# A change to a kernel

A Trainium2 kernel in Tile for eight cores. Each change is traced through the code before it is run; then its result is given, and at the end why.

## The inputs

From the reference program:

~~~python
kernel_name = 'mk_adaln_d1_jaxref_r8_e971c3'
~~~

The reference program's inputs, by name, type and shape, before any split over the cores:

~~~text
L0_attn_x: bfloat16 [1, 2048, 256]
L0_attn_w_qa: bfloat16 [256, 96]
L0_attn_q_a_norm_w: bfloat16 [96]
L0_attn_w_qb: bfloat16 [96, 3072]
L0_attn_w_kva: bfloat16 [256, 128]
L0_attn_kv_a_norm_w: bfloat16 [64]
L0_attn_w_kvb: bfloat16 [64, 4096]
L0_attn_w_o: bfloat16 [2048, 256]
L0_ffn_w_gate: bfloat16 [256, 8]
L0_ffn_wi_0: bfloat16 [8, 256, 128]
L0_ffn_wi_1: bfloat16 [8, 256, 128]
L0_ffn_wo: bfloat16 [8, 128, 256]
L0_c: bfloat16 [1, 256]
L0_wmod: bfloat16 [256, 1536]
~~~

## The kernel

This version passes the check below.

~~~python
from itertools import islice
import numpy as np
import ml_dtypes
import concourse.bass as bass
from concourse import mybir
BF = mybir.dt.bfloat16
F32 = mybir.dt.float32
ALU = mybir.AluOpType
ACTF = mybir.ActivationFunctionType
GROUPS = [list(range(8))]
S, D, H, NB = 2048, 256, 16, 16
QL, KL, DN, DR = 96, 64, 128, 64
SCALE = 1.0 / np.sqrt(192.0)
def input_shard_spec():
    ax = ("core_a", "core_b", "hbm")
    return {
        "L0_attn_w_qb": (None, ax),
        "L0_attn_w_kvb": (None, ax),
        "L0_attn_w_o": (ax, None),
    }
def _tables():
    inv = (1.0 / (10000.0 ** (np.arange(0, DR, 2, dtype=np.float32) / DR))).astype(np.float32)
    fr = np.outer(np.arange(S, dtype=np.float32), inv)
    emb = np.concatenate((fr, fr), -1)
    cos, sin = np.cos(emb), np.sin(emb)
    tok = np.concatenate((cos, sin), -1).reshape(2, 8, 8, 16, 128)
    tok = tok.transpose(2, 1, 3, 0, 4).reshape(8, 128, 2, 128)
    tra = np.stack((cos.T, sin.T), 1).reshape(DR, 2, 4, 512).transpose(2, 0, 1, 3)
    tra = np.concatenate((tra, tra), 1)
    con = np.zeros((128, 11, 128), np.float32)
    con[:, 0] = np.eye(128)
    con[:, 1] = np.triu(np.ones((128, 128)))
    con[:, 2] = -1e30 * np.tril(np.ones((128, 128)), -1)
    for e in range(8):
        con[e, 3 + e, :] = 1.0
    b = ml_dtypes.bfloat16
    return tok.astype(b), tra.astype(b), con.astype(b)
def kernel(tc, ins, outs):
    nc = tc.nc
    out = outs[0][0]
    x = ins["L0_attn_x"][0]
    tok_np, tra_np, con_np = _tables()
    tok_d = nc.inline_tensor(tok_np, name="tok_tab")
    tra_d = nc.inline_tensor(tra_np, name="tra_tab")
    con_d = nc.inline_tensor(con_np, name="con_tab")
    with tc.sbuf_pool(name="w", bufs=1) as wp, tc.sbuf_pool(name="a", bufs=2) as ap_, \
            tc.psum_pool(name="ps", bufs=1) as pp:
        def wt(shape, dt=BF, name=None):
            return wp.tile(shape, dt, name=name)
        def mm_ps(shape, dt=F32):
            return pp.tile(shape, dt, name="mm", tag="mm", bufs=2)
        pid = nc.sync.partition_id()
        xv = x.rearrange("(b r p) d -> r b p d", r=8, p=16)
        idt = wt([128, 3, 128], name="idt")
        esel = wt([128, 8, 128], name="esel")
        xt = [wt([128, D], name=f"xt{j}") for j in range(2)]
        cs = wt([128, 2, 128], name="cs")
        cT = wt([128, 2], name="cT")
        wmA = wt([128, 2, 512], name="wmA")
        wmB = wt([128, 2, 1024], name="wmB")
        wcat = wt([128, 2, 288], name="wcat")
        wqb = wt([QL, 384], name="wqb")
        wkvb = wt([KL, 512], name="wkvb")
        wo_a = wt([128, 2, 256], name="wo_a")
        wqn_b = wt([QL, 1], name="wqn_b")
        wkn_b = wt([KL, 1], name="wkn_b")
        wqn = wt([QL, 1], F32, name="wqn")
        wkn = wt([128, 1], F32, name="wkn")
        tra = [wt([128, 2, 512], name=f"tra{j}") for j in range(4)]
        wg = wt([128, 2, 8], name="wg")
        wi0 = [wt([128, 8, 128], name=f"wi0{k}") for k in range(2)]
        wi1 = [wt([128, 8, 128], name=f"wi1{k}") for k in range(2)]
        wo = wt([128, 8, 256], name="wo")
        wm = ins["L0_wmod"][:, :].rearrange("(k p) n -> p k n", p=128)
        nc.scalar.dma_start(out=cT[:], in_=ins["L0_c"][0].rearrange("(k p) -> p k", p=128))
        nc.scalar.dma_start(out=wmA[:], in_=wm[:, :, 0:512])
        nc.sync.dma_start(out=xt[0][:], in_=xv[bass.ds(pid, 1), 0:8])
        nc.sync.dma_start(out=idt[:], in_=con_d[:, 0:3, :])
        nc.sync.dma_start(out=wcat[:, :, 96:224], in_=ins["L0_attn_w_kva"][:, :].rearrange("(k p) n -> p k n", p=128))
        nc.sync.dma_start(out=wcat[:, :, 0:96], in_=ins["L0_attn_w_qa"][:, :].rearrange("(k p) n -> p k n", p=128))
        nc.sync.dma_start(out=xt[1][:], in_=xv[bass.ds(pid, 1), 8:16])
        nc.sync.dma_start(out=cs[:], in_=tok_d[bass.ds(pid, 1)].rearrange("o p j d -> (o p) j d"))
        nc.gpsimd.dma_start(out=wqn_b[:], in_=ins["L0_attn_q_a_norm_w"][:].rearrange("(p o) -> p o", o=1))
        nc.gpsimd.dma_start(out=wkn_b[:], in_=ins["L0_attn_kv_a_norm_w"][:].rearrange("(p o) -> p o", o=1))
        nc.sync.dma_start(out=wqb[:], in_=ins["L0_attn_w_qb"][:, :])
        nc.sync.dma_start(out=wkvb[:], in_=ins["L0_attn_w_kvb"][:, :])
        nc.sync.dma_start(out=tra[0][:], in_=tra_d[0])
        nc.sync.dma_start(out=tra[1][:], in_=tra_d[1])
        nc.sync.dma_start(out=wmB[:], in_=wm[:, :, 512:1536])
        nc.sync.dma_start(out=wo_a[:], in_=ins["L0_attn_w_o"][:, :].rearrange("(h p) n -> p h n", p=128))
        def after(dma, dep):
            tc.add_manual_dep(dma.ins, dep.ins.name,
                              mybir.DependencyInfo(mybir.DependencyClass.Sync, mybir.DependencyReason.DATA),
                              reason="bulk load after the gather's operands")
        bulk = [
            (tra[2][:], tra_d[2]),
            (wo[:], ins["L0_ffn_wo"][:, :, :].rearrange("e p n -> p e n")),
            (tra[3][:], tra_d[3]),
            (wg[:], ins["L0_ffn_w_gate"][:, :].rearrange("(k p) n -> p k n", p=128)),
            (wi0[0][:], ins["L0_ffn_wi_0"][:, 0:128, :].rearrange("e p m -> p e m")),
            (wi0[1][:], ins["L0_ffn_wi_0"][:, 128:256, :].rearrange("e p m -> p e m")),
            (wi1[0][:], ins["L0_ffn_wi_1"][:, 0:128, :].rearrange("e p m -> p e m")),
            (wi1[1][:], ins["L0_ffn_wi_1"][:, 128:256, :].rearrange("e p m -> p e m")),
            (esel[:], con_d[:, 3:11, :]),
        ]
        def load_after(dep):
            if bulk:
                dst, src = bulk.pop(0)
                after(nc.sync.dma_start(out=dst, in_=src), dep)
        ident = idt[:, 0]
        tri = idt[:, 1]
        nhalf = wt([128, 2], F32, name="nhalf")
        nc.gpsimd.memset(nhalf[:], -0.5)
        th = wt([128, 2], F32, name="th")
        sc2 = wt([128, 2], F32, name="sc2")
        sc = wt([128, 2], name="sc")
        def silu_c():
            nc.scalar.activation(out=th[:], in_=cT[:], func=ACTF.Tanh, scale=0.5)
            nc.vector.scalar_tensor_tensor(out=sc2[:], in0=th[:], scalar=1.0, in1=cT[:], op0=ALU.add, op1=ALU.mult)
            nc.vector.tensor_scalar(out=sc[:], in0=sc2[:], scalar1=0.5, scalar2=None, op0=ALU.mult)
        mod = wt([128, 8], F32, name="mod")
        def modcols(wm_, col0, dst):
            ps = mm_ps([128, 4])
            for m in range(4):
                for k in range(2):
                    nc.tensor.matmul(ps[:, m:m + 1], wm_[:, k, col0 + 128 * m:col0 + 128 * m + 128], sc[:, k:k + 1],
                                     start=(k == 0), stop=(k == 1))
            nc.vector.tensor_copy(out=mod[:, dst:dst + 2], in_=ps[:, 0:2])
            nc.vector.tensor_scalar(out=mod[:, dst + 2:dst + 4], in0=ps[:, 2:4], scalar1=1.0, scalar2=None, op0=ALU.add)
        def rot_cols(dst, src, n):
            d = dst.rearrange("p k (i two) -> p k i two", two=2)
            s = src.rearrange("p k (i two) -> p k i two", two=2)
            nc.gpsimd.tensor_scalar(out=d[:, :, :, 0], in0=s[:, :, :, 1], scalar1=-1.0, scalar2=0.0, op0=ALU.mult, op1=ALU.add)
            nc.gpsimd.tensor_copy(out=d[:, :, :, 1], in_=s[:, :, :, 0])
        def ln_stats(src, sl, tag):
            st = ap_.tile([128, 6], F32, name="st" + tag)
            nc.vector.bn_stats(out=st[sl], in_=src[sl])
            mv = ap_.tile([128, 2], F32, name="mv" + tag)
            nc.vector.bn_aggr(out=mv[sl], in_=st[sl])
            rs = ap_.tile([128, 1], F32, name="rs" + tag)
            nc.gpsimd.tensor_scalar(out=rs[sl], in0=mv[sl, 1:2], scalar1=1e-5, scalar2=None, op0=ALU.add)
            nc.gpsimd.tensor_tensor(out=rs[sl], in0=rs[sl], in1=nhalf[sl, 0:1], op=ALU.pow)
            return mv, rs
        def ln_apply(src, stats, mi, sl, hT, psum, tag, split, mid=None):
            mv, rs = stats
            xn = ap_.tile([128, 256], BF, name="xn" + tag)
            nc.vector.tensor_scalar(out=xn[sl], in0=src[sl], scalar1=mv[sl, 0:1], scalar2=rs[sl], op0=ALU.subtract, op1=ALU.mult)
            if mid:
                mid()
            for k in range(2):
                ps = psum([128, 128], BF)
                nc.tensor.transpose(ps[:, sl], xn[sl, 128 * k:128 * k + 128], idt[sl, 0, sl])
                if k and split:
                    nc.scalar.activation(out=hT[k][:, sl], in_=ps[:, sl], func=ACTF.Identity, scale=mod[:, mi + 3:mi + 4],
                                         bias=mod[:, mi + 1:mi + 2])
                else:
                    nc.vector.tensor_scalar(out=hT[k][:, sl], in0=ps[:, sl], scalar1=mod[:, mi + 2 + k:mi + 3 + k],
                                            scalar2=mod[:, mi + k:mi + k + 1], op0=ALU.mult, op1=ALU.add)
        kq = [wt([128, 8, 128], name=f"kq{i}") for i in range(4)]
        va = [wt([128, 8, 72], name=f"va{j}") for j in range(2)]
        wvo_all = wt([128, 8, 256], name="wvo_all")
        ya = [wt([128, n, 256], name=f"ya{n}{k}") for k, n in enumerate((8, 8))]
        o_in = [wt([128, 8, 128], name=f"oin{g}") for g in range(2)]
        mine = [wt([128, 2, 128], name=f"mine{j}") for j in range(2)]
        kt = [wt([128, 128], name=f"kt{j}") for j in range(2)]
        kT = [wt([128, 4, 8, 16], name=f"kT{i}") for i in range(4)]
        wn = wt([96, 128], name="wn")
        wc = wt([96, 2, 64], name="wc")
        wr = wt([96, 2, 64], name="wr")
        def big(shape, dt=F32):
            return pp.tile(shape, dt, name="s", tag="s", bufs=4)
        def warm(n):
            ps = big([128, 512])
            for _ in range(n):
                nc.tensor.matmul(ps[:], ident, tra[0][:, 0], start=True, stop=True)
        def p1_a(j):
            return ln_stats(xt[j], slice(0, 128), "p")
        def p1_b(j, stats, mid=None):
            hT = [ap_.tile([128, 128], BF, name=f"hT{k}p") for k in range(2)]
            ln_apply(xt[j], stats, 0, slice(0, 128), hT, mm_ps, "p", True, mid)
            return hT
        def p1_c(j, hT):
            y = big([128, 288])
            for k in range(2):
                nc.tensor.matmul(y[:], hT[k][:], wcat[:, k], start=(k == 0), stop=(k == 1))
            ss = ap_.tile([128, 2], F32, name="ss")
            junk = ap_.tile([128, 96], F32, name="junk")
            nc.scalar.activation(out=junk[:], in_=y[:, 0:96], func=ACTF.Square, scale=float(96 ** -0.5), accum_out=ss[:, 0:1])
            nc.scalar.activation(out=junk[:, 0:64], in_=y[:, 96:160], func=ACTF.Square, scale=0.125, accum_out=ss[:, 1:2])
            kr = ap_.tile([128, 128], F32, name="kr")
            nc.vector.tensor_tensor(out=kr[:], in0=y[:, 160:288], in1=cs[:, j], op=ALU.mult)
            nc.vector.tensor_tensor(out=kt[j][:, 64:128], in0=kr[:, 0:64], in1=kr[:, 64:128], op=ALU.add)
            return y, ss
        def p1_r(ss):
            rr = ap_.tile([128, 2], F32, name="rr")
            nc.gpsimd.tensor_scalar(out=rr[:], in0=ss[:], scalar1=1e-6, scalar2=None, op0=ALU.add)
            nc.gpsimd.tensor_tensor(out=rr[:], in0=rr[:], in1=nhalf[:, 0:2], op=ALU.pow)
            return rr
        def p1_d(j, y, rr):
            qn = ap_.tile([128, 96], BF, name="qn")
            nc.vector.tensor_scalar(out=kt[j][:, 0:64], in0=y[:, 96:160], scalar1=rr[:, 1:2], scalar2=None, op0=ALU.mult)
            nc.scalar.activation(out=qn[:], in_=y[:, 0:96], func=ACTF.Copy, scale=rr[:, 0:1])
            return qn
        def p1_e(j, qn):
            psk, psq = big([128, 2, 64], BF), big([128, 2, 64], BF)
            nc.tensor.transpose(psk[:].rearrange("p c n -> p (c n)"), kt[j][:], ident)
            nc.tensor.transpose(psq[0:96].rearrange("p c n -> p (c n)"), qn[:], ident)
            nc.vector.tensor_scalar(out=mine[j][:, :, 0:64], in0=psk[:], scalar1=wkn[:], scalar2=None, op0=ALU.mult)
            nc.scalar.activation(out=mine[j][0:96, :, 64:128], in_=psq[0:96], func=ACTF.Copy, scale=wqn[:])
        cc, sems = None, []
        def send(dst, src, **pat):
            sem = sems.pop(0)
            inc = cc.remote_dma_broadcast_einops(dst, src, remote_sem=sem, **pat)
            cc.wait_inc(sem, inc, acquire=[dst])
        def gather_v(j):
            send(va[j][:, :, 0:64], kt[j][:, 0:64], repeat="R (b p) l -> S (R p) b l", sizes=dict(p=16))
        def gather_kq(j, m):
            send(kq[2 * j + m][:], mine[j][:, m], repeat="R p f -> S p R f")
        def kview(i):
            return kq[i][:, :, 0:64].rearrange("q r (b p) -> q b r p", p=16)
        def absorb_T():
            ps = mm_ps([128, 4, 128], BF)
            for h in range(2):
                nc.tensor.transpose(ps[:, h, 0:96], wqb[:, 192 * h:192 * h + 128], idt[0:96, 0, 0:96])
                nc.tensor.transpose(ps[:, 2 + h, 0:64], wkvb[:, 256 * h:256 * h + 128], idt[0:64, 0, 0:64])
                nc.tensor.transpose(ps[:, 2 + h, 64:128], wkvb[:, 256 * h + 128:256 * h + 256], idt[0:64, 0, 0:64])
            wT = wt([128, 4, 128], name="wT")
            nc.scalar.copy(out=wT[:, 0:2, 0:96], in_=ps[:, 0:2, 0:96])
            nc.scalar.copy(out=wT[:, 2:4], in_=ps[:, 2:4])
            return wT
        def absorb_mm():
            ps = mm_ps([128, 2, 64])
            for h in range(2):
                nc.tensor.matmul(ps[0:96, h], wT[:, h, 0:96], wT[:, 2 + h, 0:64], start=True, stop=True)
            nc.scalar.copy(out=wn[:], in_=ps[0:96].rearrange("p h n -> p (h n)"))
        wog = wt([128, 8, 256], name="wog")
        ga = wt([128, 256], F32, name="ga")
        gb = wt([128, 256], F32, name="gb")
        scb = wt([128, 2, 128], name="scb")
        wkn2 = wt([128, 1], F32, name="wkn2")
        wvo = wt([128, 256], name="wvo")
        def modrow(g, col0):
            ps = mm_ps([128, 256])
            for k in range(2):
                nc.tensor.matmul(ps[:], scb[:, k], wmB[:, k, col0:col0 + 256], start=(k == 0), stop=(k == 1))
            sg = ap_.tile([128, 256], F32, name="sg")
            mg = ap_.tile([128, 256], F32, name="mg")
            nc.vector.tensor_scalar(out=sg[:], in0=ps[:], scalar1=0.0, scalar2=0.5, op0=ALU.is_ge, op1=ALU.subtract)
            nc.vector.tensor_tensor(out=mg[:], in0=ps[:], in1=sg[:], op=ALU.mult)
            nc.vector.scalar_tensor_tensor(out=g[:], in0=mg[:], scalar=0.125, in1=sg[:], op0=ALU.max, op1=ALU.mult)
        def value_out():
            modrow(ga, 0)
            yield
            ps = mm_ps([128, 256])
            for h in range(2):
                nc.tensor.matmul(ps[64 * h:64 * h + 64], wT[:, 2 + h, 64:128], wo_a[:, h], start=True, stop=True)
            nc.vector.scalar_tensor_tensor(out=wvo[:], in0=ps[:], scalar=wkn2[:], in1=ga[:], op0=ALU.mult, op1=ALU.mult)
            send(wvo_all[:], wvo[:], repeat="R p f -> S p R f")
            yield
        def ffn_weights():
            modrow(gb, 768)
            modcols(wmB, 256, 4)
            yield
            for e in range(8):
                nc.gpsimd.tensor_tensor(out=wog[:, e], in0=wo[:, e], in1=gb[:], op=ALU.mult)
        qts = {}
        rcs = wt([128, 4, 2, 4, 1], F32, name="rcs")
        def qproj(i):
            qa = kq[i][0:96, :, 64:128].rearrange("q r (b p) -> q b r p", p=16)
            qt = ap_.tile([128, 2, 512], BF, name="qt")
            qts[i] = qt
            t = []
            for k, w in enumerate((wc, wr)):
                ps = mm_ps([128, 512])
                nc.tensor.matmul(ps[:], w[:].rearrange("p h n -> p (h n)"), qa, start=True, stop=True)
                t_ = ap_.tile([128, 512], BF, name=f"t{k}")
                nc.vector.tensor_tensor(out=t_[:], in0=ps[:], in1=tra[i][:, k], op=ALU.mult)
                t.append(t_)
            yield
            pn = mm_ps([128, 512])
            nc.tensor.matmul(pn[:], wn[:], qa, start=True, stop=True)
            for h in range(2):
                if i < 2:
                    nc.scalar.copy(out=qt[0:64, h], in_=pn[64 * h:64 * h + 64])
                else:
                    nc.vector.tensor_copy(out=qt[0:64, h], in_=pn[64 * h:64 * h + 64])
                nc.vector.tensor_tensor(out=qt[64:128, h], in0=t[0][64 * h:64 * h + 64], in1=t[1][64 * h:64 * h + 64], op=ALU.add)
            yield
        okn = wt([1, 8], F32, name="okn")
        def count_safe():
            f = ap_.tile([128, 32], F32, name="f")
            r = rcs[:].rearrange("p i h s o -> p (i h s o)")
            nc.vector.tensor_scalar(out=f[:], in0=r, scalar1=float(np.exp(-60.0)), scalar2=None, op0=ALU.is_ge)
            f2 = ap_.tile([128, 32], F32, name="f2")
            cnt = ap_.tile([128, 1], F32, name="cnt")
            nc.vector.scalar_tensor_tensor(out=f2[:], in0=r, scalar=float(np.exp(50.0)), in1=f[:], op0=ALU.is_le,
                                           op1=ALU.mult, accum_out=cnt[:])
            cntb = ap_.tile([128, 1], BF, name="cntb")
            nc.vector.tensor_copy(out=cntb[:], in_=cnt[:])
            return cntb
        def share_safe(cntb):
            ps = mm_ps([1, 1])
            nc.tensor.matmul(ps[:], cntb[:], ones[:], start=True, stop=True)
            mine_ok = wt([1, 1], F32, name="mine_ok")
            nc.vector.tensor_copy(out=mine_ok[:], in_=ps[:])
            send(okn[:], mine_ok[:], repeat="R p f -> S p (R f)")
        def unsafe_flag():
            tot = ap_.tile([1, 1], F32, name="tot")
            nc.vector.reduce_sum(out=tot[:], in_=okn[:], axis=mybir.AxisListType.X)
            flag = wt([1, 1], mybir.dt.int32, name="flag")
            nc.vector.tensor_scalar(out=flag[:], in0=tot[:], scalar1=float(8 * 128 * 32), scalar2=None, op0=ALU.is_lt)
            return flag
        def exact(i):
            qt = qts[i]
            mx = ap_.tile([128, 8], F32, name="mx")
            for h in range(2):
                for sb in range(4):
                    part = ap_.tile([128, 4], F32, name="part")
                    for c in range(i + 1):
                        nk = 512 if c < i else 128 * sb + 128
                        ps = big([128, 512])
                        nc.tensor.matmul(ps[:, 0:nk], qt[:, h, 128 * sb:128 * sb + 128],
                                         kT[c][:].rearrange("q b r p -> q (b r p)")[:, 0:nk], start=True, stop=c < i)
                        if c == i:
                            nc.tensor.matmul(ps[:, 128 * sb:nk], idt[:, 2], ident, start=False, stop=True)
                        nc.vector.reduce_max(out=part[:, c:c + 1], in_=ps[:, 0:nk], axis=mybir.AxisListType.X)
                    nc.vector.reduce_max(out=mx[:, 4 * h + sb:4 * h + sb + 1], in_=part[:, 0:i + 1], axis=mybir.AxisListType.X)
            ng = ap_.tile([128, 8], BF, name="ng")
            nc.vector.tensor_scalar(out=ng[:], in0=mx[:], scalar1=-1.0, scalar2=None, op0=ALU.mult)
            ps = mm_ps([8, 128], BF)
            nc.tensor.transpose(ps[:], ng[:], ident)
            ngT = ap_.tile([8, 128], BF, name="ngT")
            nc.vector.tensor_copy(out=ngT[:], in_=ps[:])
            o = pp.tile([128, 2, 512], F32, name="o")
            ot = o[:, :, 0:260].rearrange("p h (s l) -> p h s l", l=65)
            for kb in range(4 * i + 4):
                j, b = divmod(kb, 8)
                r = max(0, kb - 4 * i)
                q0 = 128 * r
                kTb = kT[kb // 4][:, kb % 4].rearrange("q r p -> q (r p)")
                p = ap_.tile([128, 2, 512], BF, name="p", bufs=5)
                for h in range(2):
                    s = big([128, 512])
                    nc.tensor.matmul(s[:, q0:512], kTb, qt[:, h, q0:512], start=True, stop=False)
                    if kb >= 4 * i:
                        nc.tensor.matmul(s[:, q0:q0 + 128], ident, idt[:, 2], start=False, stop=False)
                    for sb in range(r, 4):
                        nc.tensor.matmul(s[:, 128 * sb:128 * sb + 128], esel[0:8, 4 * h + sb], ngT[:], start=False, stop=sb == 3)
                    nc.scalar.activation(out=p[:, h, q0:512], in_=s[:, q0:512], func=ACTF.Exp, scale=float(SCALE))
                for h in range(2):
                    for sb in range(r, 4):
                        nc.tensor.matmul(ot[:, h, sb], p[:, h, 128 * sb:128 * sb + 128], va[j][:, b, 0:65],
                                         start=(kb == 0 and sb == 0), stop=(kb == 4 * i + sb), skip_group_check=True)
            on = ap_.tile([128, 4, 128], BF, name="on")
            rc = rcs[:, i]
            nc.vector.reciprocal(out=rc, in_=ot[:, :, :, 64:65])
            nc.vector.tensor_tensor(out=on[:].rearrange("p s (h l) -> p h s l", h=2), in0=ot[:, :, :, 0:64],
                                    in1=rc.broadcast_to([128, 2, 4, 64]), op=ALU.mult)
            dst = o_in[i // 2][64 * (i % 2):64 * (i % 2) + 64]
            send(dst, on[:], rearrange="R (S p) b l -> S (b p) R l", sizes=dict(p=16))
        def attention():
            todo, o = [], {}
            def mask(i, kb, p):
                if i > 1 and kb >= 4 * i:
                    q0 = 128 * (kb - 4 * i)
                    nc.vector.tensor_tensor(out=p[:, :, q0:q0 + 128], in0=p[:, :, q0:q0 + 128],
                                            in1=idt[:, 1:2].broadcast_to([128, 2, 128]), op=ALU.mult)
            def av(i, kb, p):
                j, b = divmod(kb, 8)
                if kb == 0:
                    o[0] = pp.tile([128, 2, 512], F32, name="o")
                    o[1] = ap_.tile([128, 4, 128], BF, name="on")
                ot = o[0][:, :, 0:260].rearrange("p h (s l) -> p h s l", l=65)
                for h in range(2):
                    for sb in range(max(0, kb - 4 * i), 4):
                        nc.tensor.matmul(ot[:, h, sb], p[:, h, 128 * sb:128 * sb + 128], va[j][:, b, 0:65],
                                         start=(kb == 0 and sb == 0), stop=(kb == 4 * i + sb), skip_group_check=True)
                if kb < 4 * i + 3:
                    return
                on, rc = o[1], rcs[:, i]
                nc.vector.reciprocal(out=rc, in_=ot[:, :, :, 64:65])
                nc.vector.tensor_tensor(out=on[:].rearrange("p s (h l) -> p h s l", h=2), in0=ot[:, :, :, 0:64],
                                        in1=rc.broadcast_to([128, 2, 4, 64]), op=ALU.mult)
                dst = o_in[i // 2][64 * (i % 2):64 * (i % 2) + 64]
                send(dst, on[:], rearrange="R (S p) b l -> S (b p) R l", sizes=dict(p=16))
            for i in range(4):
                for kb in range(4 * i + 4):
                    qt = qts[i]
                    q0 = 128 * max(0, kb - 4 * i)
                    kTb = kT[kb // 4][:, kb % 4].rearrange("q r p -> q (r p)")
                    neg = kb >= 4 * i and i < 2
                    p = ap_.tile([128, 2, 512], BF, name="p", bufs=5)
                    for h in range(2):
                        s = big([128, 512])
                        nc.tensor.matmul(s[:, q0:512], kTb, qt[:, h, q0:512], start=True, stop=not neg)
                        if neg:
                            nc.tensor.matmul(s[:, q0:q0 + 128], ident, idt[:, 2], start=False, stop=True)
                        ex = nc.scalar.activation(out=p[:, h, q0:512], in_=s[:, q0:512], func=ACTF.Exp, scale=float(SCALE))
                    if i:
                        load_after(ex)
                    todo.append((i, kb, p))
                    yield i, kb
                    if len(todo) > 1:
                        mask(*todo[-2])
                    if len(todo) > 2:
                        av(*todo.pop(0))
            mask(*todo[-1])
            while todo:
                av(*todo.pop(0))
        ones = wt([128, 1], name="ones")
        nc.vector.memset(ones[:], 1.0)
        x1s = [wt([128, 256], F32, name=f"x1{g}") for g in range(2)]
        hTs = [[wt([128, 128], name=f"hT{g}{k}") for k in range(2)] for g in range(2)]
        def project(g, sl, tail=False):
            n = sl.stop - sl.start
            tag = f"o{g}{sl.start}"
            psb = big if tail else mm_ps
            oT = ap_.tile([128, 8, n], BF, name="oT" + tag, bufs=1)
            for q in range(2):
                ps = psb([128, 4, n], BF)
                for r in range(4):
                    nc.tensor.transpose(ps[:, r], o_in[g][sl, 4 * q + r], idt[sl, 0, sl])
                if q and tail:
                    nc.scalar.copy(out=oT[:, 4 * q:4 * q + 4], in_=ps[:])
                else:
                    nc.vector.tensor_copy(out=oT[:, 4 * q:4 * q + 4], in_=ps[:])
            yield
            ps = psb([128, 256])
            for r in range(8):
                nc.tensor.matmul(ps[sl], oT[:, r], wvo_all[:, r], start=(r == 0), stop=(r == 7))
                if r == 3 and not tail:
                    yield
            nc.vector.tensor_tensor(out=x1s[g][sl], in0=ps[sl], in1=xt[g][sl], op=ALU.add)
            stats = ln_stats(x1s[g], sl, tag)
            yield
            yield
            yield
            ln_apply(x1s[g], stats, 4, sl, hTs[g], psb, tag, tail)
            yield
        def ffn(g, tail=False, mid=None):
            hT, x1 = hTs[g], x1s[g]
            tag = f"f{g}"
            psb = big if tail else mm_ps
            def small(shape, dt=F32, nm=""):
                return ap_.tile(shape, dt, name=nm + tag, bufs=1)
            def hidden(ww, q):
                hh = psb([128, 4, 128])
                for e in range(4):
                    for k in range(2):
                        nc.tensor.matmul(hh[:, e], ww[k][:, 4 * q + e], hT[k][:], start=(k == 0), stop=(k == 1))
                return hh
            yield
            lg = mm_ps([128, 8])
            for k in range(2):
                nc.tensor.matmul(lg[:], hT[k][:], wg[:, k], start=(k == 0), stop=(k == 1))
            ls = small([128, 8], nm="ls")
            nc.vector.tensor_copy(out=ls[:], in_=lg[:])
            m8 = small([128, 8], nm="m8")
            nc.vector.max(out=m8[:], in_=ls[:])
            ex = small([128, 8], nm="ex")
            nc.vector.tensor_scalar(out=ex[:], in0=ls[:], scalar1=m8[:, 0:1], scalar2=None, op0=ALU.subtract)
            ee = small([128, 8], nm="ee")
            nc.scalar.activation(out=ee[:], in_=ex[:], func=ACTF.Exp)
            gg, gs, gn = small([128, 8], nm="gg"), small([128, 1], nm="gs"), small([128, 8], BF, nm="gn")
            gT = small([8, 128], BF, nm="gT")
            it = small([128, 8, 128], BF, nm="it")
            def gates():
                nc.vector.scalar_tensor_tensor(out=gg[:], in0=ls[:], scalar=m8[:, 1:2], in1=ee[:], op0=ALU.is_ge, op1=ALU.mult, accum_out=gs[:])
                nc.vector.reciprocal(out=gs[:], in_=gs[:])
                nc.vector.tensor_scalar(out=gn[:], in0=gg[:], scalar1=gs[:], scalar2=2.0, op0=ALU.mult, op1=ALU.mult)
            def gatesT():
                ps = mm_ps([8, 128], BF)
                nc.tensor.transpose(ps[:], gn[:], ident)
                nc.vector.tensor_copy(out=gT[:], in_=ps[:])
            def gate_rows(q):
                G = mm_ps([128, 4, 128])
                for e in range(4):
                    nc.tensor.matmul(G[:, e], esel[0:8, 4 * q + e], gT[:], start=True, stop=True)
                return G
            def glu(tt, h0, h1, q):
                aa = ap_.tile([128, 4, 128], BF, name="aa")
                nc.vector.scalar_tensor_tensor(out=aa[:], in0=tt[:], scalar=1.0, in1=h0[:], op0=ALU.add, op1=ALU.mult)
                bb = ap_.tile([128, 4, 128], BF, name="bb")
                nc.vector.tensor_tensor(out=bb[:], in0=aa[:], in1=h1[:], op=ALU.mult)
                return bb
            bb = []
            if tail:
                hs, tt, h1s, bbs = [], [], [], []
                for q in range(2):
                    hs.append((hidden(wi0, q), hidden(wi1, q)))
                    tt_ = ap_.tile([128, 4, 128], BF, name="tt")
                    nc.scalar.activation(out=tt_[:], in_=hs[q][0][:], func=ACTF.Tanh, scale=0.5)
                    tt.append(tt_)
                    h1_ = ap_.tile([128, 4, 128], BF, name="h1")
                    nc.scalar.copy(out=h1_[:], in_=hs[q][1][:])
                    h1s.append(h1_)
                gates()
                bbs.append(glu(tt[0], hs[0][0], h1s[0], 0))
                gatesT()
                if mid:
                    mid()
                Gs = []
                for q in range(2):
                    G = gate_rows(q)
                    g_ = ap_.tile([128, 4, 128], BF, name="Gs")
                    nc.scalar.copy(out=g_[:], in_=G[:])
                    Gs.append(g_)
                bbs.append(glu(tt[1], hs[1][0], h1s[1], 1))
                for q in range(2):
                    nc.vector.tensor_tensor(out=it[:, 4 * q:4 * q + 4], in0=bbs[q][:], in1=Gs[q][:], op=ALU.mult)
            else:
                for q in range(2):
                    h0 = hidden(wi0, q)
                    tt_ = ap_.tile([128, 4, 128], BF, name="tt")
                    nc.scalar.activation(out=tt_[:], in_=h0[:], func=ACTF.Tanh, scale=0.5)
                    if q == 0:
                        gates()
                    yield
                    h1 = hidden(wi1, q)
                    yield
                    bb.append(glu(tt_, h0, h1, q))
                gatesT()
                yield
                for q in range(2):
                    G = gate_rows(q)
                    nc.vector.tensor_tensor(out=it[:, 4 * q:4 * q + 4], in0=bb[q][:], in1=G[:], op=ALU.mult)
                    yield
            ps = psb([128, 256])
            for e in range(8):
                nc.tensor.matmul(ps[:], it[:, e], wog[:, e], start=(e == 0), stop=(e == 7))
            ym = small([128, 256], BF, nm="ym")
            nc.vector.tensor_tensor(out=ym[:], in0=ps[:], in1=x1[:], op=ALU.add)
            for q in range(2 if tail else 1):
                nb = 4 if tail else 8
                rows = slice(64 * q, 64 * q + 16 * nb)
                send(ya[g][:, 4 * q:4 * q + nb], ym[rows], repeat="R (b p) f -> S (R p) b f", sizes=dict(p=16))
                r0 = 1024 * g + 512 * q
                nc.sync.dma_start(out=out[r0:r0 + 128 * nb].rearrange("(b q) d -> q b d", q=128), in_=ya[g][:, 4 * q:4 * q + nb])
            yield
        side = []
        def step():
            while side:
                try:
                    next(side[0])
                    return
                except StopIteration:
                    side.pop(0)
        def drain(g):
            for _ in g:
                pass
        ET = mybir.EngineType
        shared = [t[:] for t in (*kq, *ya, *o_in, wvo_all, okn)] + [t[:, :, 0:64] for t in va]
        with tc.manual_schedule(engines={ET.PE, ET.Activation, ET.DVE, ET.Pool}), \
                tc.collective(replica_groups=GROUPS, shared_outs=shared, sems=15) as cc:
            sems = list(cc.sems)
            silu_c()
            for j in range(2):
                nc.gpsimd.memset(mine[j][96:128, :, 64:128], 0.0)
                nc.gpsimd.memset(va[j][:, :, 64:65], 1.0)
            for k in range(2):
                nc.vector.tensor_copy(out=scb[:, k], in_=sc[:, k:k + 1].broadcast_to([128, 128]))
            nc.vector.memset(wkn[:], 1.0)
            nc.vector.tensor_copy(out=wkn[0:64], in_=wkn_b[:])
            st0 = p1_a(0)
            modcols(wmA, 0, 0)
            rot_cols(wcat[:, :, 224:288], wcat[:, :, 160:224], 64)
            st1 = []
            h0_ = p1_b(0, st0, lambda: st1.extend(p1_a(1)))
            nc.vector.tensor_copy(out=wqn[:], in_=wqn_b[:])
            for h in range(2):
                nc.vector.tensor_scalar(out=wkn2[64 * h:64 * h + 64], in0=wkn_b[:], scalar1=4.0, scalar2=None, op0=ALU.mult)
            y0, ss0 = p1_c(0, h0_)
            rr0 = p1_r(ss0)
            h1_ = p1_b(1, st1)
            qn0 = p1_d(0, y0, rr0)
            y1, ss1 = p1_c(1, h1_)
            gather_v(0)
            p1_e(0, qn0)
            gather_kq(0, 0)
            gather_kq(0, 1)
            rr1 = p1_r(ss1)
            wqbr = wqb[:].rearrange("p (h n) -> p h n", h=2)[:, :, 128:192]
            nc.gpsimd.tensor_copy(out=wc[:], in_=wqbr)
            rot_cols(wr[:], wqbr, 64)
            wT = absorb_T()
            qn1 = p1_d(1, y1, rr1)
            absorb_mm()
            p1_e(1, qn1)
            gather_kq(1, 0)
            gather_v(1)
            gather_kq(1, 1)
            warm(2)
            nc.vector.tensor_copy(out=kT[0][:], in_=kview(0))
            drain(qproj(0))
            warm(2)
            def kcopies(*js):
                for i in js:
                    nc.vector.tensor_copy(out=kT[i][:], in_=kview(i))
                yield
            qp = [None] + [qproj(i) for i in (1, 2, 3)]
            pre = [project(0, slice(0, 128)), project(1, slice(0, 64)), project(1, slice(64, 128), True)]
            f0 = ffn(0)
            side.extend((qp[1], kcopies(1), value_out(), qp[2], kcopies(2, 3), ffn_weights(), qp[3], pre[0], islice(f0, 7), pre[1]))
            for i, kb in attention():
                if i == 0 or 1 < kb < 14:
                    step()
                if i == 3 and kb > 12:
                    warm(1)
                if kb == 4 * i + 3 and i < 3:
                    drain(qp[i + 1])
            while side:
                step()
            drain(f0)
            warm(2)
            next(pre[2])
            warm(1)
            next(pre[2])
            cntb = count_safe()
            warm(3)
            share_safe(cntb)
            warm(3)
            drain(pre[2])
            warm(1)
            flag = []
            drain(ffn(1, True, lambda: flag.append(unsafe_flag())))
        bad = nc.values_load(flag[0][0:1, 0:1], min_val=0, max_val=1)
        with tc.If(bad != 0):
            with tc.collective(replica_groups=GROUPS, shared_outs=[t[:] for t in (*ya, *o_in)], sems=7) as cc:
                sems = list(cc.sems)
                for i in range(4):
                    drain(qproj(i))
                    exact(i)
                for g in range(2):
                    drain(project(g, slice(0, 128)))
                    drain(ffn(g, g == 1))
~~~

## The check

Each version is built for the chip and then run in the instruction-level simulator with its race detector on. The run must end, and the outputs must be finite and agree with the reference within bounds. A version can fail by a data race, a semaphore race, a deadlock, NaN or inf, wrong values, a read of memory that it has not written, or a refusal by the build. The simulator fills memory that was never written with NaN and refuses most reads of bytes that still belong to an earlier tile. Tile gives a tile its slot at its first write; tiles of one tag take their slots in the order in which the code first writes them, while other ready work may be reordered; a deadlock over slots is found when the kernel is built. The race detector takes semaphore waits and drains, with what follows from them, as order. Queue order serves between TensorE's matmuls and transposes, except in the row-tile case below; on another engine it does not order a compute instruction's write after an earlier compute instruction's read, whatever the distance. It also counts as data races, when nothing orders them, two engines on one PSUM bank and 32-partition quadrant, reads included; two matmuls from different row tiles of one tiling mode into one bank and quadrant; and two Pool instructions in which different Q7 cores both read or both write the same 16 partitions, the cores being counted from each operand's start partition. A wait on an engine's compute instruction covers its earlier compute instructions. Most reads of SBUF or PSUM bytes last written under another tensor's name are refused, padding included.

## Change 1, to the kernel above

~~~diff
--- before.py
+++ after.py
@@ -187,10 +187,11 @@
             junk = ap_.tile([128, 96], F32, name="junk")
             nc.scalar.activation(out=junk[:], in_=y[:, 0:96], func=ACTF.Square, scale=float(96 ** -0.5), accum_out=ss[:, 0:1])
             nc.scalar.activation(out=junk[:, 0:64], in_=y[:, 96:160], func=ACTF.Square, scale=0.125, accum_out=ss[:, 1:2])
+            return y, ss
+        def p1_k(j, y):
             kr = ap_.tile([128, 128], F32, name="kr")
             nc.vector.tensor_tensor(out=kr[:], in0=y[:, 160:288], in1=cs[:, j], op=ALU.mult)
             nc.vector.tensor_tensor(out=kt[j][:, 64:128], in0=kr[:, 0:64], in1=kr[:, 64:128], op=ALU.add)
-            return y, ss
         def p1_r(ss):
             rr = ap_.tile([128, 2], F32, name="rr")
             nc.gpsimd.tensor_scalar(out=rr[:], in0=ss[:], scalar1=1e-6, scalar2=None, op0=ALU.add)
@@ -262,12 +263,12 @@
             modcols(wmB, 256, 4)
             yield
             for e in range(8):
-                nc.gpsimd.tensor_tensor(out=wog[:, e], in0=wo[:, e], in1=gb[:], op=ALU.mult)
+                more.append(lambda e=e: nc.gpsimd.tensor_tensor(out=wog[:, e], in0=wo[:, e], in1=gb[:], op=ALU.mult))
         qts = {}
         rcs = wt([128, 4, 2, 4, 1], F32, name="rcs")
         def qproj(i):
             qa = kq[i][0:96, :, 64:128].rearrange("q r (b p) -> q b r p", p=16)
-            qt = ap_.tile([128, 2, 512], BF, name="qt")
+            qt = ap_.tile([128, 2, 512], BF, name="qt", bufs=4)
             qts[i] = qt
             t = []
             for k, w in enumerate((wc, wr)):
@@ -396,7 +397,7 @@
                         if neg:
                             nc.tensor.matmul(s[:, q0:q0 + 128], ident, idt[:, 2], start=False, stop=True)
                         ex = nc.scalar.activation(out=p[:, h, q0:512], in_=s[:, q0:512], func=ACTF.Exp, scale=float(SCALE))
-                    if i:
+                    if i or kb == 0:
                         load_after(ex)
                     todo.append((i, kb, p))
                     yield i, kb
@@ -537,8 +538,10 @@
                 r0 = 1024 * g + 512 * q
                 nc.sync.dma_start(out=out[r0:r0 + 128 * nb].rearrange("(b q) d -> q b d", q=128), in_=ya[g][:, 4 * q:4 * q + nb])
             yield
-        side = []
+        side, more = [], []
         def step():
+            if more:
+                more.pop(0)()
             while side:
                 try:
                     next(side[0])
@@ -560,24 +563,26 @@
             for k in range(2):
                 nc.vector.tensor_copy(out=scb[:, k], in_=sc[:, k:k + 1].broadcast_to([128, 128]))
             nc.vector.memset(wkn[:], 1.0)
-            nc.vector.tensor_copy(out=wkn[0:64], in_=wkn_b[:])
             st0 = p1_a(0)
             modcols(wmA, 0, 0)
             rot_cols(wcat[:, :, 224:288], wcat[:, :, 160:224], 64)
             st1 = []
             h0_ = p1_b(0, st0, lambda: st1.extend(p1_a(1)))
+            nc.vector.tensor_copy(out=wkn[0:64], in_=wkn_b[:])
             nc.vector.tensor_copy(out=wqn[:], in_=wqn_b[:])
             for h in range(2):
                 nc.vector.tensor_scalar(out=wkn2[64 * h:64 * h + 64], in0=wkn_b[:], scalar1=4.0, scalar2=None, op0=ALU.mult)
             y0, ss0 = p1_c(0, h0_)
+            h1_ = p1_b(1, st1)
+            p1_k(0, y0)
             rr0 = p1_r(ss0)
-            h1_ = p1_b(1, st1)
             qn0 = p1_d(0, y0, rr0)
+            gather_v(0)
             y1, ss1 = p1_c(1, h1_)
-            gather_v(0)
             p1_e(0, qn0)
             gather_kq(0, 0)
             gather_kq(0, 1)
+            p1_k(1, y1)
             rr1 = p1_r(ss1)
             wqbr = wqb[:].rearrange("p (h n) -> p h n", h=2)[:, :, 128:192]
             nc.gpsimd.tensor_copy(out=wc[:], in_=wqbr)
@@ -600,9 +605,9 @@
             qp = [None] + [qproj(i) for i in (1, 2, 3)]
             pre = [project(0, slice(0, 128)), project(1, slice(0, 64)), project(1, slice(64, 128), True)]
             f0 = ffn(0)
-            side.extend((qp[1], kcopies(1), value_out(), qp[2], kcopies(2, 3), ffn_weights(), qp[3], pre[0], islice(f0, 7), pre[1]))
+            side.extend((qp[1], kcopies(1), qp[2], value_out(), kcopies(2, 3), ffn_weights(), qp[3], pre[0], islice(f0, 7), pre[1]))
             for i, kb in attention():
-                if i == 0 or 1 < kb < 14:
+                if i == 0 or 1 < kb < 14 and (i, kb) != (1, 7):
                     step()
                 if i == 3 and kb > 12:
                     warm(1)
~~~

### Trace

1. The hunks in order.
- `p1_c` loses the `kr` and `kt[j][:, 64:128]` lines, which become `p1_k(j, y)`.
- `ffn_weights` appends eight lambdas to `more` instead of issuing the Pool multiplies into `wog`.
- `qt` gets `bufs=4`.
- `load_after(ex)` also runs at i=0, kb=0.
- `side, more = [], []`, and `step()` first pops one entry of `more`.
- The `wkn[0:64]` copy moves after `p1_b(0)`. `p1_b(1)` precedes `p1_k(0)`, `p1_r(ss0)` and `p1_d(0)`, and `gather_v(0)` precedes `p1_c(1)`.
- `p1_k(1, y1)` follows the first key gathers.
- `qp[2]` precedes `value_out()` in `side`.
- The step at (1, 7) is skipped.

2. Is every byte of `kt[j]` written before it is sent or transposed? For j=0, `p1_k(0, y0)` writes columns 64:128 and `p1_d(0, y0, rr0)` writes 0:64. Next comes `gather_v(0)`, which reads `kt[j][:, 0:64]`, and later `p1_e(0, qn0)` transposes all 128 columns. For j=1, `p1_k(1, y1)` and `p1_d(1, y1, rr1)` both stand before `p1_e(1, qn1)` and `gather_v(1)`. Both halves exist under the same name at each read.

3. Can the tag "s" deadlock, now that `y0` is read later? First writes go `y0`, `y1`, psk(0), psq(0): four slots, `bufs=4`. psk(1) then takes `y0`'s slot. The last readers of `y0` are `p1_k(0)` and `p1_d(0)`, both ahead of any DVE or ScalarE work that needs psk(1). The last readers of `y1` are `p1_k(1)` and `p1_d(1)`, both before `p1_e(1)`. No reader stands behind the write that waits for it.

4. Is there a cycle among the manually ordered engines here? On DVE the order is the xn and hT work of `p1_b(1)`, then kr0, the `kt[0]` halves, and psk(0) into `mine[0]`. On PE it is the `y0` matmuls, the transposes for h1, the `y1` matmuls, then the transposes of `kt[0]` and `qn0`. h1 needs only `st1`, whose statistics were issued in the `mid` call of `p1_b(0)`. Pool's `p1_r(ss0)` needs the Square accumulators, which come early on ScalarE. `y1` needs hT of tile 1, which DVE and ScalarE produce before anything that waits for `y1`. All edges point backwards in the code. `kr`, `hT`, `xn`, `ss`, `rr` and `qn` each have two uses here and two slots.

5. DVE and ScalarE both read the `y0` bank. Does the later `p1_k` collide with the Square reads? The Trainium skill's PSUM page says two engines on one bank and quadrant collide, reads included. The kernel leaves every such pair to Tile, which serializes same-bank accesses of two engines within a tensor. `p1_k` is an ordinary tracked access outside any critical section, and that closes it.

6. `wkn`: `nc.vector.memset(wkn[:], 1.0)` still comes first, the copy into 0:64 later, and the first read is `scalar1=wkn[:]` in `p1_e(0)`, later again. `wkn2` reads `wkn_b`, not `wkn`. Closed by code order.

7. What does the step sequence become? Attention steps at i=0, kb 0..3 (4), i=1, kb 2..6 (5), i=2, kb 2..11 (10), and i=3, kb 2..13 (12), so 31.
- i=0: qp1, qp1, kcopies(1), qp2 first half.
- i=1: kb2 qp2 second half, kb3 and kb4 `value_out`, kb5 kcopies(2,3), kb6 `modrow(gb)` and `modcols`.
- i=2: kb2 ends `ffn_weights` (eight appends) and runs the first half of qp3. kb3 pops e=0 and finishes qp3. kb4..kb9 run the six yields of pre[0]. kb10 pops e=7 and begins f0.
- i=3: kb2..kb6 reach f0's seventh yield, and kb7..kb12 run pre[1].

kT[1] is copied at i=0 kb2, before i=1 kb4. kT[2] and kT[3] are copied at i=1 kb5, before i=2. `qts[3]` is complete at i=2 kb3.

8. Is every `wog[:, e]` written before its read? Pops at i=2, kb3..kb10 cover e=0..7, and `e=e` fixes each index. The reader `it[:, e], wog[:, e]` lies after f0's eighth yield, reached by `drain(f0)` after attention. `gb` was written at i=1 kb6, and `wo` is loaded at i=1 kb0. Each lambda is a Pool multiply of SBUF operands, disjoint outputs in column blocks, all from partition 0, so Q7 core k keeps its own partitions.

9. Does `qp[2]` read `tra[2]` too early? It now multiplies by `tra[2]` at i=0 kb3. The old condition `if i:` would have loaded it only at i=1 kb0. The new condition issues the first bulk entry, `(tra[2][:], tra_d[2])`, right after the exponential of (0,0), before that yield. So the write precedes the read by three steps. Remaining bulk: wo at (1,0), tra[3] at (1,1), through esel at (1,7). tra[3] precedes qp3.

10. Could that load form a cycle? It waits for `ex` of (0,0), which needs `qts[0]`, `kT[0]` and the s tiles only. DVE waits for the load at kb3, and nothing before `ex` depends on that DVE work. `kq[2]` comes from `gather_kq(1, 0)`, sent before attention. No edge returns.

11. With `qt` at two slots, qt2 written at i=0 kb3 would need qt0's slot while (0,*) scores still ran. With `bufs=4`, qt0..qt3 each have a slot, and the four repeats in the `If` reuse released ones. Growth is 4 KiB per partition. Constant tiles come to roughly 80 KiB and the rotating pool to around 60, far under the 208 usable.

12. mm slots: qproj's tiles and `value_out`'s tiles are all consumed before their yields, and the side list runs one generator at a time. `project` alone holds one mm tile over a yield; the popped lambdas are Pool work and take no PSUM, and by then qp3 is exhausted, so `drain(qp[3])` adds nothing.

13. Sends and semaphores: six gathers, o of i=0 (at (1,1)), `value_out` (at (1,4)), three more o sends, `okn`, one ya and two ya give 15, equal to `sems=15`. `pre[0]` at i=2 kb4 follows the o send of i=1 at (2,1) and `wvo_all` at (1,4). `pre[1]` at i=3 kb7 follows the i=2 send at (3,1). The order is the same on every core.

14. Weighing: no fault was met. The riskiest new access is the earlier read of `tra[2]` in `qproj(2)`, closed by `if i or kb == 0:` together with `bufs=4` for its slot. The deferred `wog` writes come next, with all eight popped by i=2 kb10. The lowering of the sends is not printed, but their data dependencies remain backward. The forecast is that the version will pass.

Verdict before the run: it passes the check (chance of passing: 90 in 100).

### Result

The version passed the check.

## Why change 1 passed

A near version read memory that it had not written, or went out of bounds:

~~~text
concourse.bass_interp.WorkerFailure: Worker process crashed during simulation: 1 (exit code 1), 2 (exit code 1), 3 (exit code 1), 5 (exit code 1), 6 (exit code 1), 7 (exit code 1), 8 (exit code 1)
Worker 1 raised RuntimeError: Attempt to read data for sbuf tensor tra2_123 (id: 24) accessed memory that's uninitialized
(The other workers' errors are in this exception's `raised`, and on stderr.)
~~~

From that version to this one:

~~~diff
--- before.py
+++ after.py
@@ -398,5 +398,5 @@
                             nc.tensor.matmul(s[:, q0:q0 + 128], ident, idt[:, 2], start=False, stop=True)
                         ex = nc.scalar.activation(out=p[:, h, q0:512], in_=s[:, q0:512], func=ACTF.Exp, scale=float(SCALE))
-                    if i:
+                    if i or kb == 0:
                         load_after(ex)
                     todo.append((i, kb, p))
~~~

The easiest place to break is the read of `tra[2]`. The new `side` order puts `qp[2]` before `value_out()`. Steps at i=0 go kb 0 and 1 to `qp[1]`, kb 2 to `kcopies(1)`, and kb 3 to the first half of `qp[2]`, where `in1=tra[i][:, k]` reads `tra[2]`.

That tile is filled only by the first entry of `bulk`. Under `if i:` the first pop comes at i=1, kb=0, so the code writes the read ahead of its only load. No earlier write exists for Tile to make the read wait for. The near version's message fits exactly: "Attempt to read data for sbuf tensor tra2_123 ... uninitialized".

`if i or kb == 0:` issues that load after the exponentials of (0, 0), before the first yield. The read now follows a recorded write and waits for it. That exponential needs nothing from `qp[2]`, so no cycle arises. The later entries keep their order, each one block earlier than under `if i:`: `wo` at (1, 0), `tra[3]` at (1, 1), `esel` at (1, 7).

In the kernel before the change, `value_out()` took the steps at (0, 3) and (1, 2), and `qp[2]` began at (1, 3), after the load at (1, 0). The deciding rule, that a dependency runs from an earlier written access to a later one, comes from the code order and the message.

On a chip. No chip run of this version is shown, and a pass in the simulator leaves that open.

The trace in hindsight. The forecast was right. Step 9 decided it: the load at (0, 0) precedes the read at (0, 3), and the near version's message confirms that this line matters.

Step 11 is false in "qt2 written at i=0 kb3": the first half of `qproj` only writes the `t` tiles, and `qt` is first written after the first yield, at (1, 2). By then every (0, kb) score is issued, so step 14's reliance on `bufs=4` is not needed for that.

Step 12 is false in "`project` alone holds one mm tile over a yield": the non-tail `ffn` also holds `h0` over one yield and both `h0` and `h1` over the next.

Steps 4 and 10 say "only" too freely: h1 also reads `xt[1]`, `mod` and `idt`, and the exponential of (0, 0) also follows the `neg` matmul on `idt`. All of these are written earlier in the code, so no edge returns.

The doubt about a cycle through the early load is settled by the pass.

To carry over. When a consumer moves earlier in a step-driven schedule, count the steps to its first read and check that the load queue has popped that buffer's load before it in the code.
